# A change to a kernel

A Trainium2 kernel in Tile for eight cores. Each change is traced through the code before it is run; then its result is given, and at the end why.

## The inputs

From the reference program:

~~~python
kernel_name = 'mk_hybrid_d1_jaxref_r8_eeeca3'
~~~

The reference program's inputs, by name, type and shape, before any split over the cores:

~~~text
L0_attn_a_x: bfloat16 [4, 1024, 128]
L0_attn_a_wq: bfloat16 [128, 128]
L0_attn_a_aq: bfloat16 [16, 128]
L0_attn_a_bq: bfloat16 [128, 16]
L0_attn_a_wk: bfloat16 [128, 128]
L0_attn_a_ak: bfloat16 [16, 128]
L0_attn_a_bk: bfloat16 [128, 16]
L0_attn_a_wv: bfloat16 [128, 128]
L0_attn_a_av: bfloat16 [16, 128]
L0_attn_a_bv: bfloat16 [128, 16]
L0_attn_a_wo: bfloat16 [128, 128]
L0_attn_a_ao: bfloat16 [16, 128]
L0_attn_a_bo: bfloat16 [128, 16]
L0_attn_b_Wq: bfloat16 [128, 128]
L0_attn_b_bq: bfloat16 [128]
L0_attn_b_Wkd: bfloat16 [128, 64]
L0_attn_b_bkd: bfloat16 [64]
L0_attn_b_Wku: bfloat16 [32, 256]
L0_attn_b_bku: bfloat16 [256]
L0_attn_b_Wo: bfloat16 [128, 128]
L0_attn_b_bo: bfloat16 [128]
L0_ffn_router_w: bfloat16 [8, 128]
L0_ffn_w1: bfloat16 [8, 512, 128]
L0_ffn_w2: bfloat16 [8, 128, 512]
~~~

## The kernel

This version passes the check below.

~~~python
import math
import ml_dtypes
import numpy as np
import concourse.bass as bass
from concourse import mybir
BF = mybir.dt.bfloat16
F32 = mybir.dt.float32
U32 = mybir.dt.uint32
ACT = mybir.ActivationFunctionType
ALU = mybir.AluOpType
ET = mybir.EngineType
D = 128
H = 16
EPS = 1e-5
SCALE = 1.0 / math.sqrt(8.0)
KB = 1024
def input_shard_spec():
    return {"L0_attn_a_x": (("core_a", "core_b"), None, None)}
class Lane:
    def __init__(self):
        self.q = []
        self.due = 0.0
class Side:
    def __init__(self):
        self.lanes = [Lane(), Lane()]
        self.now = 0.0
    def add(self, gen, lane=0):
        ln = self.lanes[lane]
        if not ln.q:
            ln.due = self.now
        ln.q.append(gen)
    def step(self, lane=0):
        ln = self.lanes[lane]
        while ln.q:
            try:
                ln.due = max(ln.due, self.now) + next(ln.q[0])
                return True
            except StopIteration:
                ln.q.pop(0)
        return False
    def advance(self, dt):
        self.now += dt
        for i, ln in enumerate(self.lanes):
            while ln.q and ln.due <= self.now:
                self.step(i)
    def until(self, cond):
        while not cond():
            a = self.step(0)
            b = self.step(1)
            assert a or b
    def drain(self):
        while self.step(0) or self.step(1):
            pass
def kernel(tc, ins, outs):
    nc = tc.nc
    out = outs[0]
    groups = [list(range(8))]
    bf = ml_dtypes.bfloat16
    eye = np.eye(128, dtype=bf)
    hm = np.zeros((128, 16), np.float32)
    for p in range(128):
        hm[p, p // 8] = 1.0
    kk = np.arange(128)[:, None]
    qq = np.arange(64)[None, :]
    dm = np.stack([(kk <= 2 * qq + p) for p in range(2)]).astype(bf)
    eye_d = nc.inline_tensor(eye, name="eye_c")
    hm_d = nc.inline_tensor(hm, name="hm_c")
    dm_d = nc.inline_tensor(dm, name="dm_c")
    with (
        tc.sbuf_pool(name="cst", bufs=1) as cst,
        tc.sbuf_pool(name="wk", bufs=2) as wk,
        tc.sbuf_pool(name="pp", bufs=1) as pp,
        tc.psum_pool(name="ps", bufs=1) as ps,
    ):
        cnt = {"big": 0, "hp": 0, "y": 0}
        def big():
            i = cnt["big"] % 3
            cnt["big"] += 1
            return ps.tile([128, 1024], F32, name=f"big{i}", offset=i * 4 * KB)
        def hpt():
            i = cnt["hp"] % 2
            cnt["hp"] += 1
            return ps.tile([128, 1024], F32, name=f"hp{i}", offset=i * 4 * KB)
        def yt():
            i = cnt["y"] % 2
            cnt["y"] += 1
            return ps.tile([128, 2, 128], F32, name=f"y{i}", offset=(4 + i) * 2 * KB)
        def acct():
            return ps.tile([128, 2, H, 9], F32, name="acc", offset=12 * KB)
        def misc(shape, dt):
            return ps.tile(shape, dt, name="misc", offset=14 * KB)
        def pro(i, shape, dt):
            return ps.tile(shape, dt, name=f"pro{i}", offset=i * 2 * KB)
        SP, AC, PL = nc.sync, nc.scalar, nc.gpsimd
        xin = ins["L0_attn_a_x"]
        xk = cst.tile([128, 8, D], BF, name="xk")
        xv = xin[0].rearrange("(k p) d -> p k d", p=128)
        ident = cst.tile([128, 128], BF, name="ident")
        a4 = [cst.tile([64, 128], BF, name=f"a4_{i}") for i in range(2)]
        b4 = [cst.tile([128, 2, 32], BF, name=f"b4_{i}") for i in range(2)]
        w4 = cst.tile([128, 4, 128], BF, name="w4")
        hmt = cst.tile([128, 16], F32, name="hmt")
        dmt = cst.tile([128, 64], BF, name="dmt")
        xo = cst.tile([128, 4, D], BF, name="xo")
        warm = cst.tile([128, 512], BF, name="warm")
        names = ["q", "k", "v", "o"]
        for b in b4:
            nc.vector.memset(b[:], 0.0)
        nc.vector.memset(warm[:], 0.0)
        def ld(eng, dst, src):
            eng.dma_start(out=dst, in_=src)
        def ldw(eng, i):
            ld(eng, w4[:, i, :], ins[f"L0_attn_a_w{names[i]}"][:, :])
        def lda(eng, i):
            ld(eng, a4[i // 2][32 * (i % 2) : 32 * (i % 2) + 16, :], ins[f"L0_attn_a_a{names[i]}"][:, :])
        def ldb(eng, i):
            ld(eng, b4[i // 2][:, i % 2, 0:16], ins[f"L0_attn_a_b{names[i]}"][:, :])
        par_pe = nc.tensor.partition_id() % 2
        nc.scalar.preload_act_table_set("natural_log_exp_and_others")
        ld(SP, xk[:, 4:8, :], xv[:, 4:8, :])
        ld(AC, ident[:], eye_d[:, :])
        ldb(PL, 0)
        ldb(PL, 1)
        ldw(SP, 0)
        lda(AC, 0)
        ldw(SP, 1)
        lda(AC, 1)
        ld(SP, hmt[:], hm_d[:, :])
        ld(AC, xk[:, 0:4, :], xv[:, 0:4, :])
        ldb(PL, 2)
        ldb(PL, 3)
        ldw(SP, 2)
        lda(AC, 2)
        par = nc.sync.partition_id() % 2
        ld(SP, dmt[:], dm_d[bass.ds(par, 1), :, :].rearrange("a p f -> p (a f)"))
        ldw(SP, 3)
        lda(SP, 3)
        xov = xin[0].rearrange("(t p a) d -> a p t d", p=128, a=2)
        ld(SP, xo[:], xov[bass.ds(par, 1)].rearrange("a p t d -> (a p) t d"))
        rw = cst.tile([8, 128], BF, name="rw")
        ld(SP, rw[:], ins["L0_ffn_router_w"][:, :])
        w1t = cst.tile([128, 1, 4096], BF, name="w1t")
        w2t = cst.tile([128, 4, 1024], BF, name="w2t")
        nc.sync.dma_start_transpose(out=w1t[:], in_=ins["L0_ffn_w1"][:, :, :].rearrange("e f d -> (e f) d"))
        nc.sync.dma_start_transpose(out=w2t[:], in_=ins["L0_ffn_w2"][:, :, :].rearrange("e d f -> (e d) f"))
        wqb = cst.tile([128, 128], BF, name="wqb")
        ld(SP, wqb[:], ins["L0_attn_b_Wq"][:, :])
        wkd = cst.tile([128, 64], BF, name="wkd")
        ld(SP, wkd[:], ins["L0_attn_b_Wkd"][:, :])
        wku = cst.tile([65, 256], BF, name="wku")
        ld(SP, wku[0:32, :], ins["L0_attn_b_Wku"][:, :])
        ld(SP, wku[32:64, :], ins["L0_attn_b_Wku"][:, :])
        ld(SP, wku[64:65, :], ins["L0_attn_b_bku"][None, :])
        wob = cst.tile([128, 128], BF, name="wob")
        ld(SP, wob[:], ins["L0_attn_b_Wo"][:, :])
        bqb = cst.tile([128, 1], BF, name="bqb")
        ld(SP, bqb[:], ins["L0_attn_b_bq"][:, None])
        bkb = cst.tile([128, 1], BF, name="bkb")
        ld(SP, bkb[:], ins["L0_attn_b_bku"][0:128][:, None])
        bkd = cst.tile([64, 1], BF, name="bkd")
        ld(SP, bkd[:], ins["L0_attn_b_bkd"][:, None])
        bob = cst.tile([1, 128], BF, name="bob")
        ld(SP, bob[:], ins["L0_attn_b_bo"][None, :])
        ones1 = cst.tile([1, 128], BF, name="ones1")
        mhalf = cst.tile([128, 8], F32, name="mhalf")
        econ = cst.tile([128, 2], F32, name="econ")
        iot = cst.tile([128, 8], F32, name="iot")
        bkdf = cst.tile([64, 1], F32, name="bkdf")
        bkbf = cst.tile([128, 1], F32, name="bkbf")
        epst = cst.tile([128, 1], F32, name="epst")
        p0 = [pp.tile([128, 4, 256], BF, name=f"p0_{i}") for i in range(4)]
        p1 = [pp.tile([128, 4, 256], BF, name=f"p1_{i}") for i in range(3)]
        p2 = [pp.tile([128, 8, 128], BF, name=f"p2_{i}") for i in range(2)]
        p3 = [pp.tile([128, 16, 128], BF, name=f"p3_{i}") for i in range(1)]
        va = [cst.tile([128, 8, H, 9], BF, name=f"va{i}") for i in range(2)]
        qm = cst.tile([128, H, 512], BF, name="qm")
        kt = [cst.tile([128, 8, 128], BF, name=f"kt{i}") for i in range(2)]
        xr = [cst.tile([128, 2, D], F32, name=f"xr{i}") for i in range(2)]
        gla = [cst.tile([64, 8, 256], BF, name=f"gla{i}") for i in range(2)]
        gl = [cst.tile([65, 4, 64, 2], BF, name=f"gl{i}") for i in range(2)]
        bT = [cst.tile([64, 128], BF, name=f"bT{i}") for i in range(2)]
        weff = cst.tile([128, 4, 128], BF, name="weff")
        rT = cst.tile([128, 8], BF, name="rT")
        xnT = cst.tile([128, 1024], BF, name="xnT")
        qt = cst.tile([128, 512], BF, name="qt")
        sched = tc.manual_schedule(engines={ET.PE, ET.Activation, ET.DVE, ET.Pool})
        sched.__enter__()
        nc.vector.memset(epst[:], EPS)
        nc.gpsimd.memset(va[0][:, :, :, 8:9], 1.0)
        for t in p1:
            nc.gpsimd.memset(t[:, :, 0:64], 0.0)
        for t in p3:
            nc.gpsimd.memset(t[:, :, 0:64], 0.0)
        def init_late():
            nc.gpsimd.memset(mhalf[:], -0.5)
            nc.gpsimd.memset(econ[:], math.e)
            for e in range(8):
                nc.gpsimd.memset(iot[:, e : e + 1], float(e))
            nc.gpsimd.memset(va[1][:, :, :, 8:9], 1.0)
            for g in gl:
                nc.gpsimd.memset(g[64:65], 1.0)
            nc.gpsimd.memset(ones1[:], 1.0)
            nc.gpsimd.tensor_copy(bkdf[:], bkd[:])
            nc.gpsimd.tensor_copy(bkbf[:], bkb[:])
        lnt = []
        for g in range(2):
            lnt.append((
                cst.tile([128, 4, 6], F32, name=f"sta{g}"), cst.tile([128, 4, 2], F32, name=f"mva{g}"),
                cst.tile([128, 4], F32, name=f"rsa{g}"), cst.tile([128, 4, D], BF, name=f"xna{g}"),
            ))
        def ln_stats(g):
            st, mv, rs, xn = lnt[g]
            for t in range(4):
                nc.vector.bn_stats(st[:, t, :], xk[:, 4 * g + t, :])
                if t:
                    nc.vector.bn_aggr(mv[:, t - 1, :], st[:, t - 1, :])
                yield
            nc.vector.bn_aggr(mv[:, 3, :], st[:, 3, :])
        def ln_rstd(g):
            st, mv, rs, xn = lnt[g]
            nc.scalar.activation(rs[:], mv[:, :, 1], ACT.Ln, bias=epst[:])
            nc.scalar.activation(rs[:], rs[:], ACT.Exp, scale=-0.5)
        def ln_norm(g, t):
            st, mv, rs, xn = lnt[g]
            nc.vector.tensor_scalar(
                xn[:, t, :], xk[:, 4 * g + t, :], mv[:, t, 0:1], rs[:, t : t + 1], op0=ALU.subtract, op1=ALU.mult
            )
        def weights_a(i, pt):
            k = 32 * (i % 2)
            nc.tensor.matmul(pt, lhsT=w4[:, i, :], rhs=ident[:], start=True, stop=False)
            nc.tensor.matmul(
                pt, lhsT=a4[i // 2][k : k + 16, :], rhs=bT[i // 2][k : k + 16, :], start=False, stop=True
            )
        def q_proj(g, pt):
            nc.tensor.matmul(
                pt, lhsT=weff[:, 0, :],
                rhs=xnT[:, 512 * g : 512 * g + 512].rearrange("p (j a) -> p a j", a=2)[
                    :, bass.ds(par_pe, 1), :
                ].rearrange("p a j -> p (a j)"),
                start=True, stop=True,
            )
        def mask_q(src, h0, h1, half):
            for h in range(h0, h1):
                nc.vector.tensor_scalar(
                    qm[:, h, 256 * half : 256 * half + 256], src, hmt[:, h : h + 1], None, op0=ALU.mult
                )
        def mask_pool(src, h0, h1, half):
            nc.gpsimd.tensor_tensor(
                qm[:, h0:h1, 256 * half : 256 * half + 256],
                src.unsqueeze(1).to_broadcast([128, h1 - h0, 256]),
                hmt[:, h0:h1].unsqueeze(2).to_broadcast([128, h1 - h0, 256]), op=ALU.mult,
            )
        def v_proj(g, pt):
            for k in range(4):
                nc.tensor.matmul(
                    pt[:, k, :], lhsT=xnT[:, 128 * (4 * g + k) : 128 * (4 * g + k) + 128], rhs=weff[:, 2, :],
                    start=True, stop=True,
                )
        def b_t(i, pt):
            nc.tensor.matmul(pt, lhsT=b4[i][:].rearrange("p a b -> p (a b)"), rhs=ident[:], start=True, stop=True)
        wm = pro(6, [128, 512], F32)
        def warmup(n):
            for i in range(n):
                nc.tensor.matmul(wm[:, 0:128], lhsT=warm[:, 0:128], rhs=warm[:, 0:128], start=True, stop=True)
        warmup(28)
        list(ln_stats(1))
        ln_rstd(1)
        bps = pro(0, [64, 128], F32)
        b_t(0, bps[:])
        nc.scalar.mul(bT[0][:], bps[:], 1.0 / 16.0)
        wps = [pro(i, [128, 128], F32) for i in (1, 2, 3)]
        for i in range(2):
            weights_a(i, wps[i][:])
        nc.scalar.copy(weff[:, 0, :], wps[0][:])
        nc.scalar.copy(weff[:, 1, :], wps[1][:])
        tp = pro(4, [128, 4, 128], BF)
        for t in range(4):
            ln_norm(1, t)
            nc.tensor.transpose(tp[:, t, :], lnt[1][3][:, t, :], ident[:])
        ls0 = ln_stats(0)
        next(ls0)
        next(ls0)
        nc.vector.tensor_copy(xnT[:, 512:1024], tp[:].rearrange("p n f -> p (n f)"))
        bps = pro(0, [64, 128], F32)
        b_t(1, bps[:])
        nc.scalar.mul(bT[1][:], bps[:], 1.0 / 16.0)
        warmup(4)
        qp = pro(5, [128, 256], F32)
        q_proj(1, qp[:])
        kp = misc([128, 512], F32)
        nc.tensor.matmul(kp[:], lhsT=weff[:, 1, :], rhs=xnT[:, 512:1024], start=True, stop=True)
        weights_a(2, wps[2][:])
        next(ls0)
        nc.vector.tensor_copy(qt[:, 256:512], qp[:])
        nc.scalar.copy(kt[0][:, 4:8, :].rearrange("p k s -> p (k s)"), kp[:])
        nc.scalar.copy(weff[:, 2, :], wps[2][:])
        list(ls0)
        ln_rstd(0)
        warmup(6)
        mask_pool(qt[:, 256:512], 12, 16, 1)
        done = set()
        def start_v():
            vp = misc([128, 4, 128], F32)
            v_proj(1, vp)
            nc.scalar.copy(va[0][:, 4:8, :, 0:8], vp[:].rearrange("p k (h d) -> p k h d", h=H))
        def startup2():
            yield 0.6
            tp = misc([128, 4, 128], BF)
            for t in range(0, 4, 2):
                ln_norm(0, t)
                ln_norm(0, t + 1)
                yield 0.8
            for t in range(4):
                nc.tensor.transpose(tp[:, t, :], lnt[0][3][:, t, :], ident[:])
            yield 0.5
            nc.vector.tensor_copy(xnT[:, 0:512], tp[:].rearrange("p n f -> p (n f)"))
            yield 0.7
            kp = misc([128, 512], F32)
            nc.tensor.matmul(kp[:], lhsT=weff[:, 1, :], rhs=xnT[:, 0:512], start=True, stop=True)
            yield 0.5
            nc.vector.tensor_copy(kt[0][:, 0:4, :].rearrange("p k s -> p (k s)"), kp[:])
            yield 0.5
            vp = misc([128, 4, 128], F32)
            v_proj(0, vp)
            yield 0.5
            nc.vector.tensor_copy(va[0][:, 0:4, :, 0:8], vp[:].rearrange("p k (h d) -> p k h d", h=H))
            done.add("kv0")
            yield 0.6
            qp = misc([128, 256], F32)
            q_proj(0, qp[:])
            yield 0.6
            nc.vector.tensor_copy(qt[:, 0:256], qp[:])
            for h in range(4, 16, 4):
                mask_pool(qt[:, 0:256], h, h + 4, 0)
            init_late()
            for h in range(0, 4, 2):
                yield 0.6
                mask_q(qt[:, 0:256], h, h + 2, 0)
            done.add("q0")
            yield 0.6
            wps = misc([128, 128], F32)
            weights_a(3, wps[:])
            yield 0.6
            nc.vector.tensor_copy(weff[:, 3, :], wps[:])
            yield 0.6
            rps = misc([128, 8], F32)
            nc.tensor.matmul(rps[:], lhsT=rw[:], rhs=ident[0:8, 0:8], start=True, stop=True)
            yield 0.6
            nc.vector.tensor_copy(rT[:], rps[:])
            yield 0.6
        pc = [0, 0, 0, 0]
        def diag_units(half):
            u = []
            for r in range(4):
                nh = (4, 4, 8, 16)[r]
                for g in range(16 // nh):
                    u.append((half, 4 * half + r, r, range(nh * g, nh * g + nh)))
            return u
        def full_units():
            return [(1, kb, None, range(4 * g, 4 * g + 4)) for g in range(4) for kb in range(4)]
        def fill(pt, n):
            for i in range(n):
                nc.tensor.matmul(pt[:, 0:128], lhsT=warm[:, 0:128], rhs=warm[:, 0:128], start=True, stop=True)
        def attention(ktt, vat, side, after, before):
            units = diag_units(1) + full_units() + diag_units(0)
            n_u = len(units)
            sps, pts, accs = {}, {}, {}
            def views(u, sp):
                half, kb, r, heads = u
                nh = len(heads)
                if r == 1:
                    v = sp[:].rearrange("p (b f) -> p b f", b=2)[:, :, 0:384].rearrange("p b (j n) -> p b j n", j=2)
                    return v, (lambda j: v[:, j // 2, j % 2, :])
                v = sp[:].rearrange("p (j n) -> p j n", j=nh)
                return v, (lambda j: v[:, j, :])
            def scores(i):
                half, kb, r, heads = units[i]
                n = 256 if r is None else 256 - 64 * r
                before(i, units[i])
                sp = sps[i] = big()
                _, sv = views(units[i], sp)
                hi = 256 * half + 256
                for j, h in enumerate(heads):
                    nc.tensor.matmul(sv(j), lhsT=ktt[:, kb, :], rhs=qm[:, h, hi - n : hi], start=True, stop=True)
            def softexp(i):
                half, kb, r, heads = units[i]
                nh = len(heads)
                sp = sps.pop(i)
                v, _ = views(units[i], sp)
                ty = r or 0
                pool = (p0, p1, p2, p3)[ty]
                pt = pts[i] = pool[pc[ty] % len(pool)]
                pc[ty] += 1
                if ty == 1:
                    o = pt[:, :, 64:256].rearrange("p (b j) n -> p b j n", b=2)
                    dg = pt[:, :, 64:128]
                elif ty == 3:
                    o = pt[:, :, 64:128]
                    dg = o
                else:
                    o = pt[:]
                    dg = pt[:, :, 0:64]
                nc.scalar.activation(o, v, ACT.Exp, scale=SCALE)
                if r is not None:
                    nc.vector.tensor_tensor(
                        dg, dg, dmt[:].unsqueeze(1).to_broadcast([128, nh, 64]), op=ALU.mult
                    )
            def av(i):
                half, kb, r, heads = units[i]
                pt = pts.pop(i)
                last = i + 1 == n_u or units[i + 1][0] != half
                first = half not in accs
                if first:
                    accs[half] = acct()
                acc = accs[half]
                for j, h in enumerate(heads):
                    if (r or 0) < 2:
                        blocks = [(0, pt[:, j, 0:128]), (1, pt[:, j, 128:256])]
                    else:
                        blocks = [(1, pt[:, j, :])]
                    for t, ap in blocks:
                        nc.tensor.matmul(
                            acc[:, t, h, :], lhsT=ap, rhs=vat[:, kb, h, :],
                            start=first, stop=last, skip_group_check=True,
                        )
                        first = False
                if last:
                    after(half, acc)
            scores(0)
            scores(1)
            for i in range(n_u):
                dt = 0.24 if units[i][2] == 1 else 0.3
                softexp(i)
                side.advance(dt)
                if i + 2 < n_u:
                    scores(i + 2)
                side.advance(dt)
                if i >= 1:
                    av(i - 1)
                if i == n_u - 2:
                    fill(big(), 14)
                side.advance(dt)
            av(n_u - 1)
        def post_attn(half, acc, wo_ap, res, bias):
            rc = wk.tile([128, 2, H, 1], F32, name="rc")
            nc.vector.reciprocal(rc[:], acc[:, :, :, 8:9])
            cx = wk.tile([128, 2, H, 8], BF, name="cx")
            nc.vector.tensor_tensor(
                cx[:], acc[:, :, :, 0:8], rc[:].to_broadcast([128, 2, H, 8]), op=ALU.mult
            )
            def rest():
                yield 0.9
                tp = misc([128, 2, 128], BF)
                for t in range(2):
                    nc.tensor.transpose(tp[:, t, :], cx[:, t].rearrange("p h d -> p (h d)"), ident[:])
                yield 0.4
                cT = wk.tile([128, 2, 128], BF, name="cT")
                nc.vector.tensor_copy(cT[:], tp[:])
                yield 0.4
                yp = misc([128, 2, 128], F32)
                for t in range(2):
                    if bias is not None:
                        nc.tensor.matmul(yp[:, t, :], lhsT=ones1[:], rhs=bias, start=True, stop=False)
                    nc.tensor.matmul(yp[:, t, :], lhsT=cT[:, t, :], rhs=wo_ap, start=bias is None, stop=True)
                yield 0.4
                nc.vector.tensor_tensor(xr[half][:], yp[:], res, op=ALU.add)
                yield 0.5
            return rest()
        def ln_T(xt, dst, tag):
            st = wk.tile([128, 2, 6], F32, name=f"st{tag}")
            mv = wk.tile([128, 2, 2], F32, name=f"mv{tag}")
            rs = wk.tile([128, 2], F32, name=f"rs{tag}")
            xn = wk.tile([128, 2, D], BF, name=f"xn{tag}")
            for t in range(2):
                nc.vector.bn_stats(st[:, t, :], xt[:, t, :])
            for t in range(2):
                nc.vector.bn_aggr(mv[:, t, :], st[:, t, :])
            nc.vector.tensor_scalar(rs[:], mv[:, :, 1], EPS, None, op0=ALU.add)
            nc.gpsimd.tensor_tensor(rs[:], rs[:], mhalf[:, 0:2], op=ALU.pow)
            yield 2.0
            for t in range(2):
                nc.vector.tensor_scalar(
                    xn[:, t, :], xt[:, t, :], mv[:, t, 0:1], rs[:, t : t + 1], op0=ALU.subtract, op1=ALU.mult
                )
            yield 0.75
            tp = misc([128, 2, 128], BF)
            for t in range(2):
                nc.tensor.transpose(tp[:, t, :], xn[:, t, :], ident[:])
            yield 0.4
            nc.vector.tensor_copy(dst, tp[:].rearrange("p n f -> p (n f)"))
            yield 0.4
        def pre_moe(half, box):
            xT = wk.tile([128, 256], BF, name="xT")
            comb = wk.tile([128, 2, 8], F32, name="comb")
            yield from ln_T(xr[half], xT[:], "m")
            box.append((xT,))
            lp = misc([128, 2, 8], F32)
            for t in range(2):
                nc.tensor.matmul(lp[:, t, :], lhsT=xT[:, 128 * t : 128 * t + 128], rhs=rT[:], start=True, stop=True)
            yield 0.35
            mx = wk.tile([128, 2, 8], F32, name="mx")
            ix = wk.tile([128, 2, 8], U32, name="ix")
            dd = wk.tile([128, 2], F32, name="dd")
            ed = wk.tile([128, 2], F32, name="ed")
            for t in range(2):
                nc.vector.max(mx[:, t, :], lp[:, t, :])
            nc.vector.tensor_tensor(dd[:], mx[:, :, 1], mx[:, :, 0], op=ALU.subtract)
            nc.gpsimd.tensor_tensor(ed[:], econ[:], dd[:], op=ALU.pow)
            for t in range(2):
                nc.vector.max_index(ix[:, t, :], mx[:, t, :], lp[:, t, :])
            side.add(gates(mx, ix, ed, comb, box), 1)
            yield 0.1
        def gates(mx, ix, ed, comb, box):
            yield 0.7
            ixf = wk.tile([128, 2, 8], F32, name="ixf")
            nc.vector.tensor_copy(ixf[:], ix[:])
            o1 = wk.tile([128, 2, 8], F32, name="o1")
            oh = wk.tile([128, 2, 8], F32, name="oh")
            ib = iot[:].unsqueeze(1).to_broadcast([128, 2, 8])
            nc.vector.tensor_tensor(o1[:], ib, ixf[:, :, 0:1].to_broadcast([128, 2, 8]), op=ALU.is_equal)
            nc.vector.tensor_tensor(oh[:], ib, ixf[:, :, 1:2].to_broadcast([128, 2, 8]), op=ALU.is_equal)
            yield 0.5
            g = wk.tile([128, 2, 2], F32, name="g")
            nc.vector.tensor_tensor(oh[:], oh[:], ed[:].unsqueeze(2).to_broadcast([128, 2, 8]), op=ALU.mult)
            nc.vector.tensor_scalar(g[:, :, 1], ed[:], 1.0, None, op0=ALU.add)
            nc.vector.tensor_tensor(o1[:], o1[:], oh[:], op=ALU.add)
            nc.vector.reciprocal(g[:, :, 0], g[:, :, 1])
            yield 0.4
            nc.vector.tensor_tensor(comb[:], o1[:], g[:, :, 0:1].to_broadcast([128, 2, 8]), op=ALU.mult)
            box.append(comb)
            yield 0.2
        def moe(boxes, side, at_half, last=None):
            hps, hts = {}, {}
            def mm1(g):
                half, e = 1 - g // 8, g % 8
                hp = hps[g] = hpt()
                side.until(lambda: boxes[half])
                for c in range(4):
                    nc.tensor.matmul(
                        hp[:, 256 * c : 256 * c + 256], lhsT=w1t[:, 0, 512 * e + 128 * c : 512 * e + 128 * c + 128],
                        rhs=boxes[half][0][0][:], start=True, stop=True,
                    )
            def mm2(g):
                half, e = 1 - g // 8, g % 8
                hT = hts.pop(g)
                y = yt()
                for t in range(2):
                    if t:
                        side.advance(0.2)
                    for c in range(4):
                        nc.tensor.matmul(
                            y[:, t, :], lhsT=hT[:, c, 128 * t : 128 * t + 128], rhs=w2t[:, c, 128 * e : 128 * e + 128],
                            start=(c == 0), stop=(c == 3),
                        )
                side.until(lambda: len(boxes[half]) > 1)
                comb = boxes[half][1]
                for t in range(2):
                    dst = last[half][t][:] if last is not None and e == 7 else xr[half][:, t, :]
                    nc.vector.scalar_tensor_tensor(
                        dst, y[:, t, :], comb[:, t, e : e + 1], xr[half][:, t, :], op0=ALU.mult, op1=ALU.add
                    )
                if g == 7:
                    at_half()
            mm1(0)
            mm1(1)
            fill(yt().rearrange("p a b -> p (a b)"), 4)
            for g in range(16):
                hp = hps.pop(g)
                hT = hts[g] = wk.tile([128, 4, 256], BF, name="hT", bufs=3)
                nc.scalar.activation(hT[:], hp[:].rearrange("p (c n) -> p c n", c=4), ACT.Gelu)
                side.advance(0.2)
                if g + 2 < 16:
                    mm1(g + 2)
                side.advance(0.4)
                mm2(g)
                side.advance(0.2)
        pair_v = nc.vector.partition_id() // 2
        side = Side()
        state = {"masks": 0, "kv": 0}
        def latent(half):
            x3T = wk.tile([128, 256], BF, name="x3T")
            yield from ln_T(xr[half], x3T[:], "b")
            lp = misc([64, 256], F32)
            nc.tensor.matmul(lp[:], lhsT=wkd[:], rhs=x3T[:], start=True, stop=True)
            yield 0.35
            gm = wk.tile([64, 256], BF, name="gm")
            qtb = wk.tile([128, 256], BF, name="qtb")
            def exchange():
                nc.scalar.activation(gm[:], lp[:], ACT.Gelu, bias=bkdf[:])
                cm = tc.collective(replica_groups=groups, shared_outs=[gla[half][:]], sems=1)
                cc = cm.__enter__()
                (recv,) = cc.sems
                n = cc.remote_dma_broadcast_einops(gla[half][:], gm[:], remote_sem=recv, repeat="R p f -> S p R f")
                cc.wait_inc(recv, n, acquire=[gla[half][:]])
                cm.__exit__(None, None, None)
            def kv():
                nc.vector.tensor_copy(
                    gl[half][0:64].rearrange("p k s a -> p a k s"),
                    gla[half][:].rearrange("p (c a) (k s) -> p c a k s", a=2, s=64)[
                        :, bass.ds(pair_v, 1)
                    ].rearrange("p c a k s -> p (c a) k s"),
                )
                yield 0.5
                kps = misc([128, 512], F32)
                nc.tensor.matmul(
                    kps[:], lhsT=wku[0:64, 0:128], rhs=gl[half][0:64].rearrange("p k s a -> p (k s a)"),
                    start=True, stop=True,
                )
                yield 0.4
                dst = kt[1][:, 4 * half : 4 * half + 4, :].rearrange("p k s -> p (k s)")
                if half:
                    nc.scalar.activation(dst, kps[:], ACT.Identity, bias=bkbf[:])
                else:
                    nc.vector.tensor_scalar(dst, kps[:], bkbf[:, 0:1], None, op0=ALU.add)
                yield 0.8
                vps = misc([128, 4, 128], F32)
                for k in range(4):
                    nc.tensor.matmul(
                        vps[:, k, :], lhsT=gl[half][:, k].rearrange("p s a -> p (s a)"), rhs=wku[:, 128:256],
                        start=True, stop=True,
                    )
                yield 0.5
                nc.vector.tensor_copy(
                    va[1][:, 4 * half : 4 * half + 4, :, 0:8], vps[:].rearrange("p k (h d) -> p k h d", h=H)
                )
                state["kv"] += 1
                yield 0.6
            def queries():
                qps = misc([128, 256], F32)
                nc.tensor.matmul(qps[:], lhsT=wqb[:], rhs=x3T[:], start=True, stop=True)
                yield 0.4
                nc.vector.tensor_scalar(qtb[:], qps[:], bqb[:, 0:1], None, op0=ALU.add)
                mask_pool(qtb[:], 12, 16, half)
                side.add(masks(half, qtb), 1)
                yield 0.1
            exchange()
            if half:
                yield 0.3
                yield from queries()
                yield 1.8
                yield from kv()
            else:
                yield 2.9
                yield from kv()
                yield from queries()
        def masks(half, qtb):
            for h in range(0, 12, 2):
                yield 0.4
                mask_q(qtb[:], h, h + 2, half)
                state["masks"] += 2
        om = [[cst.tile([128, 128], BF, name=f"om{i}{t}") for t in range(2)] for i in range(2)]
        ob = [[cst.tile([128, 8, 128], BF, name=f"ob{i}{t}") for t in range(2)] for i in range(2)]
        ov = out.rearrange("c (t p a) d -> t p c (a d)", p=128, a=2)
        def output(half):
            cm = tc.collective(replica_groups=groups, shared_outs=[ob[half][t][:] for t in range(2)], sems=2)
            cc = cm.__enter__()
            for t in range(2):
                n = cc.remote_dma_broadcast_einops(
                    ob[half][t][:], om[half][t][:], remote_sem=cc.sems[t], repeat="R p f -> S p R f"
                )
            for t in range(2):
                cc.wait_inc(cc.sems[t], n, acquire=[ob[half][t][:]])
            cm.__exit__(None, None, None)
            yield 0.5
            for t in range(2):
                eng = nc.scalar if half == 0 and t else nc.sync
                eng.dma_start(
                    out=ov[2 * half + t], in_=ob[half][t][:].rearrange("p (c a) d -> p c (a d)", a=2)
                )
            yield 0.5
        side.add(startup2())
        boxes = [[], []]
        def after_a(half, acc):
            side.add(post_attn(half, acc, weff[:, 3, :], xo[:, 2 * half : 2 * half + 2, :], None))
            side.add(pre_moe(half, boxes[half]))
        def before_a(i, unit):
            half, kb, r, heads = unit
            if i < 3:
                mask_q(qt[:, 256:512], 4 * i, 4 * i + 4, 1)
            if i == 2:
                start_v()
            if half == 1 and r is None:
                side.until(lambda: "kv0" in done)
            if half == 0:
                side.until(lambda: "q0" in done)
        attention(kt[0], va[0], side, after_a, before_a)
        moe(boxes, side, lambda: side.add(latent(1)))
        side.until(lambda: state["masks"] >= 4)
        side.add(latent(0))
        boxes = [[], []]
        def after_b(half, acc):
            side.add(post_attn(half, acc, wob[:], xr[half][:], bob[:]))
            side.add(pre_moe(half, boxes[half]))
        def before_b(i, unit):
            half, kb, r, heads = unit
            side.until(lambda: state["masks"] >= 12 * (1 - half) + min(heads[-1] + 1, 12))
            if half == 1 and r is None:
                side.until(lambda: state["kv"] == 2)
        attention(kt[1], va[1], side, after_b, before_b)
        moe(boxes, side, lambda: side.add(output(1)), om)
        side.drain()
        side.add(output(0))
        side.drain()
        sched.__exit__(None, None, None)
~~~

## The check

Each version is built for the chip and then run in the instruction-level simulator with its race detector on. The run must end, and the outputs must be finite and agree with the reference within bounds. A version can fail by a data race, a semaphore race, a deadlock, NaN or inf, wrong values, a read of memory that it has not written, or a refusal by the build. The simulator fills memory that was never written with NaN and refuses most reads of bytes that still belong to an earlier tile. Tile gives a tile its slot at its first write; tiles of one tag take their slots in the order in which the code first writes them, while other ready work may be reordered; a deadlock over slots is found when the kernel is built.

## Change 1, to the kernel above

~~~diff
--- before.py
+++ after.py
@@ -82,7 +82,7 @@
             cnt["hp"] += 1
             return ps.tile([128, 1024], F32, name=f"hp{i}", offset=i * 4 * KB)
         def yt():
-            i = cnt["y"] % 2
+            i = cnt["y"] % 3
             cnt["y"] += 1
             return ps.tile([128, 2, 128], F32, name=f"y{i}", offset=(4 + i) * 2 * KB)
         def acct():
@@ -530,7 +530,7 @@
             box.append(comb)
             yield 0.2
         def moe(boxes, side, at_half, last=None):
-            hps, hts = {}, {}
+            hps, hts, ys = {}, {}, {}
             def mm1(g):
                 half, e = 1 - g // 8, g % 8
                 hp = hps[g] = hpt()
@@ -543,7 +543,7 @@
             def mm2(g):
                 half, e = 1 - g // 8, g % 8
                 hT = hts.pop(g)
-                y = yt()
+                y = ys[g] = yt()
                 for t in range(2):
                     if t:
                         side.advance(0.2)
@@ -552,6 +552,9 @@
                             y[:, t, :], lhsT=hT[:, c, 128 * t : 128 * t + 128], rhs=w2t[:, c, 128 * e : 128 * e + 128],
                             start=(c == 0), stop=(c == 3),
                         )
+            def combine(g):
+                half, e = 1 - g // 8, g % 8
+                y = ys.pop(g)
                 side.until(lambda: len(boxes[half]) > 1)
                 comb = boxes[half][1]
                 for t in range(2):
@@ -571,9 +574,15 @@
                 side.advance(0.2)
                 if g + 2 < 16:
                     mm1(g + 2)
-                side.advance(0.4)
+                side.advance(0.3)
+                if g:
+                    combine(g - 1)
+                side.advance(0.1)
                 mm2(g)
                 side.advance(0.2)
+            if last is None:
+                nc.scalar.preload_act_table_set("exp_and_others")
+            combine(15)
         pair_v = nc.vector.partition_id() // 2
         side = Side()
         state = {"masks": 0, "kv": 0}
@@ -637,7 +646,7 @@
             if half:
                 yield 0.3
                 yield from queries()
-                yield 1.8
+                yield 1.2
                 yield from kv()
             else:
                 yield 2.9
~~~

### Trace

1. Hunks in order.
 - `yt()`: `% 2` becomes `% 3`, so there is a new tile name `y2` at `offset=(4 + 2) * 2 * KB` = 12 KB.
 - `moe`: a dict `ys` is added.
 - `mm2`: the tile is stored as `ys[g]`.
 - A new `combine(g)` takes the lower half of the old `mm2`: the `until`, the two `scalar_tensor_tensor`, and `if g == 7: at_half()`.
 - Loop: `advance(0.4)` becomes 0.3, then `combine(g - 1)` for g ≥ 1, then 0.1.
 - After the loop: a table preload when `last is None`, then `combine(15)`.
 - `latent`: a yield goes from 1.8 to 1.2 for half 1.

2. PSUM map in moe. `hp0`, `hp1` hold 0–8 KB, `y0` 8–10, `y1` 10–12, `y2` 12–14, and `misc` 14–16. A y tile is 2·128·4 = 1024 bytes and stays inside one 2 KB bank. `acct()` also sits at 12 KB: `offset=12 * KB`, 2·16·9·4 = 1152 bytes. Is acc live while y2 is written?

3. acc's accessors are the av matmuls and, in `post_attn`, `nc.vector.reciprocal(rc[:], acc[:, :, :, 8:9])` and the `tensor_tensor` into `cx`. Both stand before `def rest()`, so they are emitted when `after(half, acc)` is called inside the last `av`. The generator `rest` reads only `cx`. So every access of acc is written before `moe(...)` begins. y2 then gets its slot at its first write, which must follow acc's release, and that release depends on those two DVE reads. Overlap of different tags by offset is already the layout's means: `big2` (8–12 KB) covers y0 and y1, and `pro(6)` covers acc. The question closes on the position of those two DVE lines.

4. Rotation by hand. In moe 1, `fill(yt()...)` takes count 0, y0; g=0 takes 1, y1; g=1 takes 2, y2; g=2 takes 3, y0; g=7 takes 8, y2; g=13 takes 14, y2; g=14 takes 15, y0; g=15 takes 16, y1. In moe 2, fill takes count 17, y2; g=0 takes 18, y0; g=15 takes 33, y0. The y2 fill in moe 2 comes after `mm1(0)` and `mm1(1)`, so it waits for the two acc reads of half 0, which stand earlier in DVE order. For acc's data those reads wait only on av matmuls earlier in PE order. No cycle.

5. Slot reuse within moe. `mm2(g)` takes the slot of `mm2(g-3)`. Its reader `combine(g-3)` is emitted in iteration g-2, ahead of `mm2(g)`. For g=2 the earlier owner is the fill tile, which has no reader. For g=3 (y1) the owner is g=0, combined in iteration 1. In the written order y(g-1) is live only until `combine(g-1)` is emitted, which is before `mm2(g)`. Since PE and DVE keep the written order under `manual_schedule`, each wait points backwards. No deadlock over y.

6. Return to acc in attention b. The last y2 of moe 1 is g=13, combined in iteration 14. The first acc of attention b comes later in the code. y1 (g=15) is read by `combine(15)`, before any `big2` of attention b is written. Both reuses follow readers already emitted.

7. Written bits. y2 matmuls leave bits set in bank 6. The first av matmul of a half has `start=first` true and 128 output partitions, so it clears the bank in all four quadrants, as the Trainium skill's PSUM page states for `first_mm`. Later ones overwrite, then add. In y, t=1's `start=(c == 0)` clears t=0's bits only after t=0's four matmuls have finished their sum. Values hold.

8. Bank collision: `combine(g-1)` on DVE may overlap `mm2(g)` on PE. Banks for g=5: y(5) has count 6, y0; y(4) has count 5, y2. They differ. `misc` in bank 7 is shared with neither.

9. Index coverage: combine runs for 0..14 inside the loop and 15 after it, each `ys.pop` once after its store. `half` and `e` are recomputed in `combine`. At g=8, `combine(7)` has half = 1 and e = 7: it writes the last update of `xr[1]` (or `om[1][t]`), then calls `at_half()`. So `latent(1)` and `output(1)` are added after their data's writers. The chain on `xr[half]` keeps order 0..7, then 8..15, on one engine.

10. `combine(15)` against what follows: `side.add(latent(0))` is after `moe(...)` returns, so `ln_T(xr[0], ...)` comes after it. In moe 2, `side.add(output(0))` is after `side.drain()`, hence after `om[0]` is written. Does `output(1)` touch om[0]? It reads `om[half]` with half 1 only.

11. `side.until(lambda: state["masks"] >= 4)` after moe 1: `latent(1)` was added in iteration 8, and its `queries` adds `masks` to lane 1. `until` steps both lanes, so the assert is met only if both are empty, and by then masks has reached 12. `side.until(lambda: len(boxes[half]) > 1)` in `combine(0)` now stands in iteration 1, and `gates` is already queued or behind `pre_moe`. It ends too.

12. wk slots with bufs=2. `comb` of half 1 is now read until iteration 8, while comb of half 0 has the second slot. The next `comb` is written in the second moe, after both. `hT` with bufs=3 is still popped in `mm2`, so its life is unchanged. `xT` is read only by the router matmul in `pre_moe` and by `mm1`.

13. The 1.2 yield. For half 1, `queries` is queued and then `kv` is written sooner. Its first DVE copy reads `gla[1]`, acquired by `cc.wait_inc(recv, n, acquire=[gla[half][:]])`. The sends depend on `gm` from ScalarE, emitted in `exchange()` before. An earlier copy can make DVE idle but needs nothing later on its queue: peers send from their own earlier Gelu. From moe 1 on, `misc` is used in lane 0 only, in order; `masks` and `gates` use none. So the shift costs time only.

14. Preload. `nc.scalar.preload_act_table_set("exp_and_others")` is the same call as at the start, with a set the Trainium skill names and lists with exp. It warns that a function missing from the active set gives garbage, but that a pass puts a load before each activation needing one. `latent(0)` later runs Gelu and attention b runs Exp; Gelu already follows an exp set in the existing code at moe 1 with no preload. The call now stands inside `manual_schedule`; the builder's handling of it there is not printed, a small residue.

15. Operands: the `scalar_tensor_tensor` is unaltered, with y as its one tensor input from PSUM and a [P,1] scalar from SBUF. Nothing new for legality.

16. Weighing: no fault was met. The riskiest new access is y2 on acc's bank, closed by `reciprocal` and the `cx` multiply standing before `def rest()`. Second comes the preload inside the manual schedule. The forecast is a pass.

Verdict before the run: it passes the check (chance of passing: 88 in 100).

### Result

The version read memory that it had not written, or went out of bounds.

~~~text
concourse.bass_interp.WorkerFailure: Worker process crashed during simulation: 1 (exit code 1), 2 (exit code 1), 3 (exit code 1), 4 (exit code 1), 5 (exit code 1), 6 (exit code 1), 7 (exit code 1), 8 (exit code 1)
Worker 1 raised RuntimeError: Attempt to read data for sbuf tensor kt1_188 (id: 49) accessed memory that's uninitialized
(The other workers' errors are in this exception's `raised`, and on stderr.)
~~~

## Trying a fix

Worker 1 reports an uninitialized read of `kt1_188`, the tile of `kt[1]`. Attention b opens with `diag_units(1)`, whose `scores` read blocks 4 to 7, yet `before_b` checks only `masks` there; `kv` is checked only for full units. The write of those blocks in `kv()` reached the code in time by the side clock alone. Before the change `latent(1)` was added at 7.8 of moe's 16.0, with that write at about 16.0. Now `combine(7)` adds it at 8.5; even with the yield at 1.2, rounding up to the ticks puts the write near 16.4, after `scores(0)`. Moving `at_half()` into `combine` sets it off. A repair must order keys and values before their readers: `state["kv"] > 0` covers `kt[1]` and the equally unguarded `va[1]`, whatever the delays.

~~~diff
--- before.py
+++ after.py
@@ -703,4 +703,5 @@
         def before_b(i, unit):
             half, kb, r, heads = unit
+            side.until(lambda: state["kv"] > 0)
             side.until(lambda: state["masks"] >= 12 * (1 - half) + min(heads[-1] + 1, 12))
             if half == 1 and r is None:
~~~

Lane 0 is first in, first out, so the first count of `kv` comes from `latent(1)`, after both its key and value copies are written. The condition ends, since that generator is already queued. It may also pull the remaining masks of half 1 forward, which only write `qm` earlier. `misc` stays in lane order and no score tile is open at `scores(0)`. What remains is a fault the crash hid, in `y2` or the second moe. Chance of passing: 90 in 100.

The patched version passed the check.

The run confirms the order: with half 1's `kv` emitted before `scores(0)`, the unwritten read is gone and no second fault shows. It is a cure, and all of the change stays. The clock numbers were not printed by any run, and the patched version was not run on a chip. The condition also draws the V projection and its copy ahead of the first scores, although `va[1]` is needed only at `av(0)`; their interleaving with those scores is given up.

## Why change 1 failed

A read counts as ordered only after a write that the code has already emitted, and here a generator's position in the code follows `yield`, `advance` and `until`. Before the change no condition protected the first scores of attention b; only the pacing did, with the write falling due in the last advance of `moe`. A chip would also be harmed: the read stands ahead of its writer, so stale SBUF would enter the scores (not run).

The trace in hindsight. Step 13 is where it went wrong: "So the shift costs time only." It looked at the shorter yield alone, found `kv` sooner, and did not set that against the later `at_half()`. Step 9 saw `at_half()` move to g=8 but checked only that its data were written. Step 11 tested whether `until` ends, not what it leaves unemitted; here it forces nothing, since `masks` is already 8 at the end of `moe`, enough for units 0 and 1.

No step visited `before_b` or asked who writes `kt[1][:, 4:8]` before `scores(0)`. Adding the yields up to the `kt` write (6.8 from the first step, before rounding to advance points) against the 7.4 left after 8.6 shows a slack of 0.6, and the roundings use more than that. A delay is a correctness matter wherever no `until` guards the reader and nothing else in the code, such as lane order or a drain, puts its writer first; the patched version supplies the `until`.

To carry over. In a kernel whose side generators are paced by `yield` and `advance`, a change to a delay or to where a generator is added needs each reader checked for an `until` on its writer; where none stands, step the pacing up to the first read.
